# Semaphore ordering of the GpSimd setup phase (constants, dispatch-table filler, padding and tile-list state) in a fused GRU and top-2 MoE kernel

A Trainium2 kernel in raw Bass, reviewed for correctness before it was run.

## The reference

~~~python
import numpy as np
import jax
import jax.numpy as jnp
def _softmax(x, axis=-1):
    return jax.nn.softmax(x, axis=axis)
def _gelu(x):
    return jax.nn.gelu(x, approximate=True)
def _silu(x):
    return jax.nn.silu(x)
def _sigmoid(x):
    return jax.nn.sigmoid(x)
def _layernorm(x, axis=-1, eps=1e-05):
    m = jnp.mean(x, axis=axis, keepdims=True)
    v = jnp.var(x, axis=axis, keepdims=True)
    return (x - m) / jnp.sqrt(v + eps)
def _scatter_add(tgt, idx, src, axis=0):
    return tgt.at[idx].add(src)
def _segment_sum(src, seg, n):
    return jax.ops.segment_sum(src, seg, n)
kernel_name = 'mk_adaln_ffn_d1_seqx_r4_936328'
def setup_inputs(seed: int=0):
    np.random.seed(seed)
    _w = jnp.asarray
    def _rec_inputs():
        import jax
        import jax.numpy as jnp
        _rk = jax.random.key(seed)
        x = -1.394e-06 + 0.9999 * jax.random.normal(jax.random.fold_in(_rk, 1), (16, 256, 512), jnp.float32)
        _lenS = 256 - jax.random.randint(jax.random.fold_in(_rk, 7), (16,), 0, max(1, 256 // 4) + 1, jnp.int32)
        _lenS2 = 256 - jax.random.randint(jax.random.fold_in(_rk, 8), (16,), 0, max(1, 256 // 4) + 1, jnp.int32)
        cond_2048 = -0.00499425 + 1.0058 * jax.random.normal(jax.random.fold_in(_rk, 11), (16, 512), jnp.float32)
        return (x, cond_2048)
    x, cond_2048 = _rec_inputs()
    def _L0_cond_setup():
        import jax, jax.numpy as jnp
        import numpy as np
        B, T, D = (16, 128, 512)
        key = jax.random.key(seed)
        k0, k1, k2, k3 = jax.random.split(key, 4)
        scale = 1.0 / np.sqrt(D)
        return {'initial_state': jax.random.normal(k0, (B, D), jnp.float32), 'inputs': jax.random.normal(k1, (B, T, D), jnp.float32), 'W_ih': jax.random.normal(k2, (D, 3 * D), jnp.float32) * scale, 'W_hh': jax.random.normal(k3, (D, 3 * D), jnp.float32) * scale, 'b_ih': jnp.zeros((3 * D,), jnp.float32), 'b_hh': jnp.zeros((3 * D,), jnp.float32)}
    _L0_cond_all = _L0_cond_setup()
    _L0_cond_in = {k: v for k, v in _L0_cond_all.items() if k in ('W_ih', 'W_hh', 'b_ih', 'b_hh')}
    del _L0_cond_all
    def _L0_ffn_setup():
        import jax, jax.numpy as jnp
        import numpy as np
        TOP_K = 2
        key = jax.random.key(seed)
        ks = jax.random.split(key, 5)
        B, T, D, E, H = (4, 512, 512, 8, 352)
        s = 1.0 / np.sqrt(D)
        sh = 1.0 / np.sqrt(H)
        return {'x': jax.random.normal(ks[0], (B, T, D), dtype=jnp.float32), 'Wg': jax.random.normal(ks[1], (E, D), dtype=jnp.float32) * s, 'W1': jax.random.normal(ks[2], (E, H, D), dtype=jnp.float32) * s, 'W2': jax.random.normal(ks[3], (E, H, D), dtype=jnp.float32) * s, 'W3': jax.random.normal(ks[4], (E, D, H), dtype=jnp.float32) * sh}
    _L0_ffn_all = _L0_ffn_setup()
    _L0_ffn_in = {k: v for k, v in _L0_ffn_all.items() if k in ('Wg', 'W1', 'W2', 'W3')}
    del _L0_ffn_all
    return {'x': x, 'cond_2048': cond_2048, 'L0_cond_W_ih': _L0_cond_in['W_ih'], 'L0_cond_W_hh': _L0_cond_in['W_hh'], 'L0_cond_b_ih': _L0_cond_in['b_ih'], 'L0_cond_b_hh': _L0_cond_in['b_hh'], 'L0_ffn_Wg': _L0_ffn_in['Wg'], 'L0_ffn_W1': _L0_ffn_in['W1'], 'L0_ffn_W2': _L0_ffn_in['W2'], 'L0_ffn_W3': _L0_ffn_in['W3']}
def reference(x, cond_2048, L0_cond_W_ih, L0_cond_W_hh, L0_cond_b_ih, L0_cond_b_hh, L0_ffn_Wg, L0_ffn_W1, L0_ffn_W2, L0_ffn_W3):
    import jax
    import jax.numpy as jnp
    def _L0_cond_ref(initial_state, inputs, W_ih, W_hh, b_ih, b_hh):
        import jax, jax.numpy as jnp
        import numpy as np
        B, T, D = (16, 128, 512)
        def cell(h, x):
            gi = x @ W_ih + b_ih
            gh = h @ W_hh + b_hh
            i_r, i_z, i_n = jnp.split(gi, 3, axis=-1)
            h_r, h_z, h_n = jnp.split(gh, 3, axis=-1)
            r = jax.nn.sigmoid(i_r + h_r)
            z = jax.nn.sigmoid(i_z + h_z)
            n = jnp.tanh(i_n + r * h_n)
            h_new = (1.0 - z) * n + z * h
            return (h_new, h_new)
        xs = jnp.swapaxes(inputs, 0, 1)
        _, hs = jax.lax.scan(cell, initial_state, xs)
        return jnp.swapaxes(hs, 0, 1)
    def _L0_ffn_ref(x, Wg, W1, W2, W3):
        import jax, jax.numpy as jnp
        import numpy as np
        TOP_K = 2
        E = Wg.shape[0]
        scores = jnp.einsum('btd,ed->bte', x, Wg)
        topk_s, topk_i = jax.lax.top_k(scores, TOP_K)
        probs = jax.nn.softmax(topk_s, axis=-1)
        onehot = (topk_i[..., None] == jnp.arange(E)).astype(x.dtype)
        w = jnp.einsum('btk,btke->bte', probs, onehot)
        y = jnp.zeros_like(x)
        for e in range(E):
            h = jax.nn.silu(jnp.einsum('btd,hd->bth', x, W1[e])) * jnp.einsum('btd,hd->bth', x, W2[e])
            y = y + w[..., e:e + 1] * jnp.einsum('bth,dh->btd', h, W3[e])
        return y
    x = x + _L0_ffn_ref(_L0_cond_ref(cond_2048, x, L0_cond_W_ih, L0_cond_W_hh, L0_cond_b_ih, L0_cond_b_hh), L0_ffn_Wg, L0_ffn_W1, L0_ffn_W2, L0_ffn_W3)
    return x
_drawn_inputs = setup_inputs
def setup_inputs(seed=0):
    import zlib
    import numpy as np
    out = dict(_drawn_inputs(seed))
    spreads = {'L0_cond_b_ih': (0.0, 0.1), 'L0_cond_b_hh': (0.0, 0.323)}
    factors = {'cond_2048': 3.616}
    for name, (base, spread) in spreads.items():
        noise = np.random.default_rng([zlib.crc32(name.encode()), seed]).standard_normal(out[name].shape)
        drawn = base * np.exp(spread * noise) if base else spread * noise
        out[name] = jnp.asarray(drawn.astype(out[name].dtype))
    for name, factor in factors.items():
        out[name] = (out[name] * factor).astype(out[name].dtype)
    return out
~~~

## The kernel before

This version failed with a data race:

~~~text
RaceCondition: Single-core race (core 0)
WRITE(filler) without proper synchronization with prior op WRITE(filler) which is Pool instruction #11, but this WRITE is only synchronized with Pool instructions through #9.
Prior Instruction I-2817 :  PL Memset out=[dt.float32@filler_set:[[514, 128], [1, 514]]] mode=Const constant=0 
Current Instruction I-2818 :  PL Iota out=[dt.int32@filler_set:[[514, 128], [2, 257]]] pattern=[[0, 257], [0, 1]] base=1048576 channel_multiplier=0  update:S[list_ops]++1
~~~

Parts that the change does not touch are left out, as marked.

~~~python
from contextlib import ExitStack
import concourse.bass as bass
from concourse import mybir
F32 = mybir.dt.float32
F32R = mybir.dt.float32r
F16 = mybir.dt.float16
I32 = mybir.dt.int32
U32 = mybir.dt.uint32
ALU = mybir.AluOpType
ACT = mybir.ActivationFunctionType
AX_X = mybir.AxisListType.X
RMAX = bass.bass_isa.ReduceOp.max
P = 128
def gru_moe_kernel(nc, x_feat, x_tok, h0_feat, w_hh, b_feat, w_gate, w_units, w_inproj, out):
    CHUNKS, _, K, TOK = x_feat.shape
    B = h0_feat.shape[2]
    D = K * P
    M = 3 * K
    E = w_gate.shape[2]
    UNITS = w_units.shape[0]
    HE = UNITS * P // E
    WI = w_inproj.shape[0]
    MW = M // WI
    STEPS = TOK // B
    T = CHUNKS * STEPS
    NTOK = T * B
    GS = P // B
    GROUPS = NTOK // P
    CAP = NTOK
    SLOTS = CAP // P
    DUMMY = E * SLOTS
    TILES = (2 * NTOK + E * (P - 1)) // P
    FULL = -((E * (P - 1) - 2 * NTOK) // P)
    NOBODY = 1 << 20
    HB = 3
    PARTS = ((0, 0), (0, 1), (1, 0))
    assert GS == 8 and E == 8 and HE == 352 and TILES == 71 and FULL == 57
    FIRST = 48
    CYCLE = 4
    MAIN_TILES = (T - FIRST) // CYCLE
    PREP_STEP = 5
# ... lines 42 to 49 left out
    HALF = TOK // 2
# ... lines 51 to 53 left out
    HEAD = M
# ... lines 55 to 58 left out
    G_AT = {t: [] for t in range(T)}
# ... lines 60 to 79 left out
    LAST = GROUPS - 1
# ... lines 81 to 92 left out
    TR_NO = {b: n for n, b in enumerate([b for b in main + tail if b[0] in ("T", "R1")])}
    ROUTED_BEFORE_A, PIECES_BEFORE_B, BEFORE_PIECE = {}, {}, {}
    routed, in_bank, tile_b, tile_a = 0, [0, 0], 0, 0
    A_BEFORE_R = {}
# ... lines 97 to 110 left out
    GRU = "R_A R_B HN_A HN_B R_HN N_PRE Z_A Z_B N_H Z_NH H_HI H_NEW H_LO".split()
    FFN = "GATE HID MAG EXP UP_SCALE DOWN_SCALE HID_LO".split()
    ROUTE = "SCORE TOP INDEX INDEX_F HOT_0 HOT_1 PAIRS GAP RANK COUNT PICK POS POS_I BASE".split()
# ... lines 114 to 117 left out
    def route(g, name):
        return len(ROUTE) * g + ROUTE.index(name) + 1
    UP1, UP2, UPS = 0, 2 * K * HE, 4 * K * HE
    UPW = UPS + 8
    DNW = 2 * HB * D
    WCOLS = UPW + DNW
    RAW2, RAW3 = K * HE, 2 * K * HE
    with ExitStack() as ctx:
        def sb(name, shape, dt=F32):
            return ctx.enter_context(nc.sbuf_tensor(name, shape, dt))
        def ps(name, shape, dt=F32):
            return ctx.enter_context(nc.psum_tensor(name, shape, dt))
        def sem(name):
            return ctx.enter_context(nc.semaphore(name))
        square = sb("square", [P, 2, P])
        ident = sb("ident", [P, P], F16)
        earlier = sb("earlier", [P, P], F16)
# ... lines 135 to 137 left out
        row_no = sb("row_no", [P, 1])
        filler = sb("filler", [P, (DUMMY + 1) * 2])
        whh = sb("whh", [P, 2, K, M * P], F16)
        bias = sb("bias", [P, 2, M])
# ... lines 142 to 167 left out
        RAWCOLS = RAW3 + HB * D
# ... lines 169 to 177 left out
        ysc = part(2 * D).rearrange("p (b d) -> p b d", b=2)
        sig = part(HE)
        hid = part(HE)
        hidT = part(2 * HB * P // 2).bitcast(F16).rearrange("p (c t) -> p c t", t=P)
        hid16 = sb("hid16", [P, 2, HB * P], F16)
        junk = sb("junk", [P, MW * K * P], F16)
        asum = sb("asum", [P, 2])
# ... lines 185 to 202 left out
        RING = 8
        mt = sb("mt", [P, RING, 2])
        fill = sb("fill", [P, E])
        done = sb("done", [P, E])
        scan = sb("scan", [P, 4, 2 * E + 1])
        ahead = sb("ahead", [P, 1])
        mine = sb("mine", [P, E])
        fold = sb("fold", [P, E])
        taken = sb("taken", [P, 1])
        next_v = sb("next_v", [P, E])
        tiles = sb("tiles", [P, 1])
        tile_list = sb("tile_list", [P, GROUPS + 1], I32)
        prep_sum = sb("prep_sum", [P, 3])
# ... lines 216 to 218 left out
        h_tok = nc.dram_tensor("h_tok", [NTOK, 2 * D], F16, kind="Internal").ap()
        meta = nc.dram_tensor("meta", [(DUMMY + 1) * P, 2], F32, kind="Internal").ap()
        wscr = nc.dram_tensor("wscr", [E + 1, P, WCOLS], F16, kind="Internal").ap()
# ... lines 222 to 229 left out
        PIECE_BANKS = (gi_ps, b_ps)
# ... lines 231 to 286 left out
        SC_W, SC_H, SC_G, SC_PW, SC_PH, SC_PG, SC_IH, SC_INV, SC_GAP = range(9)
# ... lines 288 to 292 left out
            g, s = divmod(t, GS)
            return hlog[:, g % 2, :, :, s * B:(s + 1) * B]
        RAW_PARTS = ((0, RAW2), (RAW2, RAW3), (RAW3, RAWCOLS))
        raw_total = [0, 0]
        RAW_DMAS = []
        for e in range(E):
            raw_total[e % 2] += ((e + 1) * HE - 1) // P - e * HE // P + 1 + HB
            RAW_DMAS.append(16 * raw_total[e % 2])
        def raw_in(e, w):
            lo, hi = RAW_PARTS[w]
            return raws[e % 2][:, lo:hi]
        def split_out(w, i):
            at, size = ((UP1, UP2 // 2), (UP2, UP2 // 2), (UPW, DNW // 2))[w]
            return wbuf[:, 0, at + i * size:at + (i + 1) * size]
        def wi_raw(p):
            return raws[p // 2][:, p % 2 * (MW * K * P):(p % 2 + 1) * (MW * K * P)]
        N_BIAS, N_MAGS, N_SETUP = 2, 22, 37
        def count_of(j):
            return 16 * (j // 2 + 1)
        block = ctx.enter_context(nc.Block())
        @block.sync
        def _(sp):
            def load_x(c):
                sp.wait_ge(x_lo, c + 1)
                sp.dma_start(x_raw[:], x_feat[c]).then_inc(x_loaded, 16)
            def load_raw(e):
                raw, got = raws[e % 2], raw_loaded[e % 2]
                if e < 2:
                    sp.wait_ge(wi_lo, WI)
                    sp.wait_ge(consts, 2)
                else:
                    sp.wait_ge(prep_lo, 3 * (e - 1))
                up = raw[:, 0:RAW3].rearrange("p (w k h) -> p (w k) h", w=2, k=K)
                r = e * HE
                while r < (e + 1) * HE:
                    u, r0 = divmod(r, P)
                    n = min(P - r0, (e + 1) * HE - r)
                    sp.dma_start(up[:, :, r - e * HE:r - e * HE + n],
                                 w_units[u][:, 0:2 * K * P].rearrange("p (c h) -> p c h", h=P)[:, :, r0:r0 + n]
                                 ).then_inc(got, 16)
                    r += n
                rows = w_units.rearrange("u p n -> (u p) n")[:, 2 * K * P:3 * K * P]
                for b in range(HB):
                    n = min(P, HE - b * P)
                    sp.dma_start(raw[0:n, RAW3 + b * D:RAW3 + (b + 1) * D],
                                 rows[e * HE + b * P:e * HE + b * P + n]).then_inc(got, 16)
            def store_weights(e, w):
                sp.wait_ge(prep_lo, 3 * e + w + 1)
                lo, hi = ((UP1, UP2), (UP2, UPW), (UPW, WCOLS))[w]
                sp.dma_start(wscr[e][:, lo:hi], wbuf[:, 0, lo:hi]).then_inc(prep_stored, 16)
                if e == E - 1:
                    sp.dma_start(wscr[E][:, lo:hi], wbuf[:, 0, lo:hi]).then_inc(prep_stored, 16)
            def tile_of(j):
                g = stage(j)
                sp.wait_ge(list_ready, g + 1)
                return sp.value_load(tile_list[j:j + 1, g:g + 1], min_val=0, max_val=DUMMY)
            def load_meta(j, v):
                sp.wait_ge(meta_stored, 32 * (min(stage(j), LAST) + 1))
                if j >= RING:
                    sp.wait_ge(y_added, 16 * (j - RING + 1))
                sp.dma_start(mt[:, j % RING], meta[bass.ds(v * P, P), :]).then_inc(mt_loaded[j % RING], 16)
            def load_up(j, v):
                if j < 2:
                    sp.wait_ge(prep_stored, 16 * 3 * (E + 1))
                else:
                    sp.wait_ge(ffn_ops, ffn(j - 2, "DOWN_SCALE"))
                sp.dma_start(wbuf[:, j % 2, 0:UPW],
                             wscr[bass.ds(v >> 5, 1), :, 0:UPW].rearrange("o p n -> (o p) n")
                             ).then_inc(up_loaded[j % 2], 16)
            def load_dn(j, v):
                if j >= 2:
                    sp.wait_ge(d_mm, j - 1)
                sp.dma_start(wbuf[:, j % 2, UPW:WCOLS],
                             wscr[bass.ds(v >> 5, 1), :, UPW:WCOLS].rearrange("o p n -> (o p) n")
                             ).then_inc(dn_loaded[j % 2], 16)
            def turn_x(j):
                sp.wait_ge(x_gathered[j % 2], count_of(j))
                if j >= 2:
                    sp.wait_ge(b_mm, j - 1)
                sp.dma_start_transpose(xT[:, j % 2], xg[:, j % 2]).then_inc(x_turned[j % 2], 16)
            def store_rows(g):
                sp.wait_ge(tr_taken, TR_NO["R1", g] + 1)
                sp.dma_start(h_tok[g * P:(g + 1) * P], xrow[:]).then_inc(h_stored, 16)
            sp.dma_start(x_raw[:, :, 0:HALF], x_feat[0][:, :, 0:HALF]).then_inc(x_loaded, 16)
            sp.dma_start(h_now[:, 1], h0_feat).then_inc(small_loaded, 16)
            sp.dma_start(bias[:], b_feat).then_inc(small_loaded, 16)
            sp.dma_start(wg_raw[:], w_gate).then_inc(small_loaded, 16)
            for p in range(WI):
                sp.dma_start(wi_raw(p), w_inproj[p]).then_inc(wi_loaded[p], 16)
            for k in range(K):
                sp.dma_start(whh_raw[:, k], w_hh[:, k]).then_inc(whh_loaded[k], 16)
            sp.dma_start(x_raw[:, :, HALF:TOK], x_feat[0][:, :, HALF:TOK]).then_inc(xb_loaded, 16)
            load_raw(0)
            load_raw(1)
            load_x(1)
            sp.wait_ge(filled, 1)
            sp.dma_start(meta.rearrange("(p n) c -> p (n c)", p=P), filler[:]).then_inc(meta_filled, 16)
            for i in range(4):
                n = NTOK // 4
                sp.dma_start(out[i * n:(i + 1) * n], x_tok[i * n:(i + 1) * n]).then_inc(out_ready, 16)
            vs = {}
            for t in range(T):
                e, s = divmod(t - 6, PREP_STEP)
                if 0 <= e < E and s < 3:
                    store_weights(e, s)
                    if s == 2 and e + 2 < E:
                        load_raw(e + 2)
                if t % STEPS == 2 and t >= STEPS and t // STEPS + 2 < CHUNKS:
                    load_x(t // STEPS + 2)
                if t == FROM_1:
                    load_x(2)
                if t % GS == 3 and t >= GS:
                    store_rows(t // GS - 1)
                for j in range(TILES):
                    if t == base(j) - 6:
                        vs[j] = tile_of(j)
                        load_meta(j, vs[j])
                        load_up(j, vs[j])
                    if t == base(j) - 3:
                        turn_x(j)
                    if t == base(j) - 2:
                        load_dn(j, vs[j])
            store_rows(LAST)
            j = MAIN_TILES + 2
            vs[j] = tile_of(j)
            load_meta(j, vs[j])
            for j in range(MAIN_TILES, TILES):
                if j + 1 < TILES:
                    turn_x(j + 1)
                if j + 2 < TILES:
                    load_up(j + 2, vs[j + 2])
                if j + 3 < TILES:
                    vs[j + 3] = tile_of(j + 3)
                    load_meta(j + 3, vs[j + 3])
                if j + 1 < TILES:
                    load_dn(j + 1, vs[j + 1])
        @block.gpsimd
        def _(pool):
            G = nc.gpsimd
            n_list = [0]
            def chain(ins):
                n_list[0] += 1
                ins.then_inc(list_ops, 1)
                pool.wait_ge(list_ops, n_list[0])
            def gather(j):
                pool.wait_ge(mt_loaded[j % RING], 16 * (j // RING + 1))
                pool.wait_ge(h_stored, 16 * (min(stage(j), LAST) + 1))
                if j >= 2:
                    pool.wait_ge(x_turned[j % 2], count_of(j - 2))
                else:
                    pool.wait_ge(prep_lo, 3 * E)
                pool.indirect_dma_start(
                    out=xg[:, j % 2], out_offset=None, in_=h_tok,
                    in_offset=bass.IndirectOffsetOnAxis(ap=mt[:, j % RING, 0:1].bitcast(I32), axis=0),
                    bounds_check=NTOK - 1, oob_is_err=False).then_inc(x_gathered[j % 2], 16)
            def add_rows(j):
                pool.wait_ge(y_taken, j + 1)
                if j:
                    pool.wait_ge(y_added, 16 * j)
                else:
                    pool.wait_ge(out_ready, 64)
                pool.indirect_dma_start(
                    out=out, out_offset=bass.IndirectOffsetOnAxis(ap=mt[:, j % RING, 0:1].bitcast(I32), axis=0),
                    in_=ysc[:, j % 2], in_offset=None, compute_op=ALU.add,
                    bounds_check=NTOK - 1, oob_is_err=False).then_inc(y_added, 16)
            def append(g):
                pool.wait_ge(route_ops, route(g, "POS_I"))
                pool.wait_ge(probs, 2 * (g + 1))
                if g == 0:
                    pool.wait_ge(meta_filled, 16)
                for i in range(2):
                    pool.indirect_dma_start(
                        out=meta, out_offset=bass.IndirectOffsetOnAxis(ap=pos_i[:, i:i + 1], axis=0),
                        in_=meta_sb[:, g, i], in_offset=None,
                        bounds_check=DUMMY * P - 1, oob_is_err=False).then_inc(meta_stored, 16)
            def grow(g):
                grown = scan[:, 0, E + 1:2 * E + 1]
                if g < GROUPS:
                    pool.wait_ge(route_ops, route(g, "COUNT"))
                    chain(G.tensor_tensor(fill[:], fill[:], count[:], ALU.add))
                    chain(G.tensor_scalar(grown, fill[:], float(P), None, ALU.is_ge))
                    chain(G.tensor_scalar(done[:], grown, float(-P), None, ALU.mult))
                    chain(G.tensor_tensor(fill[:], fill[:], done[:], ALU.add))
                else:
                    chain(G.tensor_scalar(grown, fill[:], 0.0, None, ALU.is_gt))
                for i in range(3):
                    n = 1 << i
                    chain(G.tensor_tensor(scan[:, i + 1, E:2 * E], scan[:, i, E:2 * E],
                                          scan[:, i, E - n:2 * E - n], ALU.add))
                chain(G.tensor_tensor(ahead[:], row_no[:], tiles[:], ALU.subtract))
                chain(G.tensor_scalar(mine[:], scan[:, 3, E:2 * E], ahead[:, 0:1], None, ALU.is_equal))
                chain(G.tensor_tensor(mine[:], mine[:], grown, ALU.mult))
                chain(G.tensor_tensor(fold[:], mine[:], next_v[:], ALU.mult))
                for n in (4, 2, 1):
                    chain(G.tensor_tensor(fold[:, 0:n], fold[:, 0:n], fold[:, n:2 * n], ALU.add))
                chain(G.tensor_tensor(taken[:], taken[:], fold[:, 0:1], ALU.add))
                chain(G.tensor_tensor(tiles[:], tiles[:], scan[:, 3, 2 * E - 1:2 * E], ALU.add))
                chain(G.tensor_tensor(tiles[:], tiles[:], scan[:, 0, 2 * E:2 * E + 1], ALU.add))
                chain(G.tensor_tensor(next_v[:], next_v[:], grown, ALU.add))
                G.tensor_copy(tile_list[:, g:g + 1], taken[:]).then_inc(list_ready, 1)
            G.memset(square[:, 0], 0.0)
            G.memset(square[:, 1], 1.0)
            chain(G.iota(row_i[:], pattern=[[0, 1]], base=0, channel_multiplier=1))
            chain(G.affine_select(out=square[:, 0], in_=square[:, 0], compare_op=ALU.not_equal, fill=1.0,
                                  base=0, pattern=[[-1, P]], channel_multiplier=1))
            G.affine_select(out=square[:, 1], in_=square[:, 1], compare_op=ALU.is_gt, fill=0.0,
                            base=0, pattern=[[1, P]], channel_multiplier=-1).then_inc(consts, 1)
            G.memset(filler[:], 0.0)
            chain(G.iota(filler[:].rearrange("p (n c) -> p n c", c=2)[:, :, 0:1].bitcast(I32),
                         pattern=[[0, DUMMY + 1], [0, 1]], base=NOBODY, channel_multiplier=0))
            pool.sem_inc(filled, 1)
            for raw in raws:
                G.memset(raw[HE - (HB - 1) * P:P, RAW3 + (HB - 1) * D:RAW3 + HB * D], 0.0)
            G.memset(scan[:], 0.0)
            G.memset(fill[:], 0.0)
            G.memset(tiles[:], 0.0)
            G.memset(taken[:], float(DUMMY))
            chain(G.iota(meta_sb[:, :, :, 0:1].rearrange("p g i c -> p g (i c)").bitcast(I32),
                         pattern=[[P, GROUPS], [0, 2]], base=0, channel_multiplier=1))
            pool.sem_inc(consts, 1)
            pool.wait_ge(setup, N_MAGS)
            G.partition_all_reduce(mags[:, 7:10], mags[:, 4:7], P, RMAX).then_inc(max_ready, 1)
            for t in range(T):
                e, s = divmod(t - 2, PREP_STEP)
                if 0 <= e < E and s == 0:
                    pool.wait_ge(prep_mag, 3 * (e + 1))
                    if e:
                        pool.wait_ge(prep_scale, e)
                    G.partition_all_reduce(prep_max_sb[:], prep_sum[:], P, RMAX).then_inc(prep_max, 1)
                for j in range(TILES):
                    if t == base(j) - 4:
                        gather(j)
                if t % GS == 4 and t >= GS:
                    append(t // GS - 1)
                    grow(t // GS - 1)
                for j in range(TILES):
                    if t == base(j) + 7:
                        add_rows(j)
            gather(MAIN_TILES + 1)
            gather(MAIN_TILES + 2)
            append(LAST)
            grow(LAST)
            grow(GROUPS)
            add_rows(MAIN_TILES - 1)
            for j in range(MAIN_TILES, TILES):
                if j + 3 < TILES:
                    gather(j + 3)
                if j >= MAIN_TILES + 2:
                    add_rows(j - 2)
            add_rows(TILES - 2)
            add_rows(TILES - 1)
            pool.wait_ge(y_added, 16 * TILES)
        @block.scalar
        def _(act):
            S = nc.scalar
            def split_x(n, c, lo, hi):
                if n == 1:
                    act.wait_ge(xb_loaded, 16)
                else:
                    act.wait_ge(x_loaded, 16 * (c + 1))
                if c:
                    act.wait_ge(gi_mm, piece_no(c, 0))
                S.copy(x_split[:, 0, :, lo:hi], x_raw[:, :, lo:hi]).then_inc(x_hi, 1)
            def take_piece(n):
                p = pieces[n]
                act.wait_ge(gi_mm, n + 1)
                S.activation(gi[:, p.chunk % 2, p.m, p.lo:p.hi], PIECE_BANKS[p.bank][:, 0:p.hi - p.lo],
                             ACT.Identity, bias=gi_bias[:, p.m:p.m + 1]).then_inc(gi_taken, 1)
            def prep(t):
                e, s = divmod(t, PREP_STEP)
                if e < E and s < 3:
                    act.wait_ge(raw_loaded[e % 2], RAW_DMAS[e])
                    lo, hi = RAW_PARTS[s]
                    if e:
                        act.wait_ge(prep_max, e)
                    S.activation(junk[:, 0:hi - lo], raws[e % 2][:, lo:hi], ACT.Abs,
                                 accum_out=prep_sum[:, s:s + 1]).then_inc(prep_mag, 1)
                e, s = divmod(t - 4, PREP_STEP)
                if 0 <= e < E and s < 3:
                    lo, hi = RAW_PARTS[s]
                    act.wait_ge(prep_scale, e + 1)
                    if e:
                        act.wait_ge(prep_stored, 16 * (3 * (e - 1) + s + 1))
                    S.activation(split_out(s, 0), raw_in(e, s), ACT.Copy, scale=prep_sc[:, s:s + 1]
                                 ).then_inc(prep_hi, 1)
            def gru_acts(t):
                act.wait_ge(gru_ops, gru(t, "R_B"))
                S.activation(rs[:], rpre[:, 1], ACT.Sigmoid).then_inc(sig_r, 1)
                act.wait_ge(gru_ops, gru(t, "N_PRE"))
                S.activation(nt[:], npre[:], ACT.Tanh).then_inc(tanh_n, 1)
                act.wait_ge(gru_ops, gru(t, "Z_B"))
                S.activation(zs[:], zpre[:, 1], ACT.Sigmoid).then_inc(sig_z, 1)
            def gate_sigmoid(j):
                act.wait_ge(a_mm, j + 1)
                S.activation(sig[:], a_ps[:, 0:HE], ACT.Sigmoid, scale=inverse(j, 0)).then_inc(sig_a, 1)
            def magnitude(j):
                act.wait_ge(ffn_ops, ffn(j, "HID"))
                S.activation(junk[:, 0:HE], hid[:], ACT.Abs, accum_out=asum[:, j % 2:j % 2 + 1]
                             ).then_inc(hid_mag, 1)
            def hidden_hi(j):
                act.wait_ge(ffn_ops, ffn(j, "UP_SCALE"))
                if j:
                    act.wait_ge(tr_mm, TR_NO["T", j - 1] + 1)
                S.activation(hid16[:, 0, 0:HE], hid[:], ACT.Copy, scale=hscale[:, 0:1]).then_inc(hid_hi, 1)
            def take_turned(j):
                act.wait_ge(tr_mm, TR_NO["T", j] + 1)
                if j:
                    act.wait_ge(d_mm, j)
                S.copy(hidT[:].rearrange("p c t -> p (c t)"), tr_ps[:, 0:2 * HB * P]).then_inc(tr_taken, 1)
            def take_rows(g):
                act.wait_ge(tr_mm, TR_NO["R1", g] + 1)
                if g:
                    act.wait_ge(h_stored, 16 * g)
                S.copy(xrow[:], tr_ps[:]).then_inc(tr_taken, 1)
            def take_y(j):
                act.wait_ge(d_mm, j + 1)
                if j >= 2:
                    act.wait_ge(y_added, 16 * (j - 1))
                S.activation(ysc[:, j % 2], y_ps[:], ACT.Copy, scale=yscale[:, j % 2:j % 2 + 1]
                             ).then_inc(y_taken, 1)
            def probabilities(g):
                act.wait_ge(route_ops, route(g, "GAP"))
                for i in range(2):
                    S.activation(meta_sb[:, g, i, 1:2], gap[:], ACT.Sigmoid,
                                 scale=sc[:, SC_GAP + i:SC_GAP + i + 1]).then_inc(probs, 1)
            split_x(0, 0, 0, HALF)
            for p in range(WI):
                act.wait_ge(wi_loaded[p], 16)
                S.copy(wih[:, p, 0], wi_raw(p)).then_inc(wi_hi, 1)
            act.wait_ge(setup, N_BIAS)
            act.wait_ge(consts, 1)
            for k in range(K):
                act.wait_ge(whh_loaded[k], 16)
                S.activation(junk[:], whh_raw[:, k], ACT.Abs, accum_out=mags[:, k:k + 1]).then_inc(whh_mag, 1)
                for m in range(MW):
                    take_piece(k * MW + m)
            split_x(1, 0, HALF, TOK)
            for t in range(T):
                gru_acts(t)
                j, s = divmod(t - FIRST, CYCLE)
                if j >= 0:
                    if s == 0:
                        gate_sigmoid(j)
                        if j:
                            take_turned(j - 1)
                    elif s == 1:
                        magnitude(j)
                    elif s == 2:
                        hidden_hi(j)
                        if j:
                            take_y(j - 1)
                if t >= GS and t % GS == 2:
                    take_rows(t // GS - 1)
                if t >= GS and t % GS == 3:
                    probabilities(t // GS - 1)
                for n, i in G_AT[t]:
                    if i == pieces[n].halves - 1:
                        take_piece(n)
                prep(t)
                if t == M:
                    split_x(2, 1, 0, TOK)
                c = t // STEPS + 1
                if t >= STEPS and t % STEPS == 0 and c < CHUNKS:
                    split_x(c + 1, c, 0, TOK)
            take_rows(LAST)
            for j in range(MAIN_TILES, TILES):
                gate_sigmoid(j)
                if j > MAIN_TILES:
                    take_y(j - 2)
                else:
                    probabilities(LAST)
                take_turned(j - 1)
                magnitude(j)
                hidden_hi(j)
            take_y(TILES - 2)
            take_turned(TILES - 1)
            take_y(TILES - 1)
        @block.vector
        def _(dve):
            V = nc.vector
            n_setup = [0]
            def chain(ins):
                n_setup[0] += 1
                ins.then_inc(setup, 1)
                dve.wait_ge(setup, n_setup[0])
            def split_x(n, lo, hi):
                dve.wait_ge(x_hi, n + 1)
                V.tensor_tensor(x_split[:, 1, :, lo:hi], x_raw[:, :, lo:hi],
                                x_split[:, 0, :, lo:hi].bitcast(F32), ALU.subtract).then_inc(x_lo, 1)
            def split_wi(p):
                dve.wait_ge(wi_hi, p + 1)
                V.tensor_tensor(wih[:, p, 1], wi_raw(p), wih[:, p, 0].bitcast(F32), ALU.subtract
                                ).then_inc(wi_lo, 1)
            def powers(pw, s, mag):
                chain(V.tensor_scalar(mag, mag, 2.0 ** -40, None, ALU.max))
                chain(V.tensor_scalar(pw.bitcast(I32), mag.bitcast(I32), 0x7F800000, None, ALU.bitwise_and))
                chain(V.tensor_scalar(s.bitcast(I32), pw.bitcast(I32), -1.0, float((127 + 14 + 127) << 23),
                                      ALU.mult, ALU.add))
            def prep(t):
                e, s = divmod(t - 3, PREP_STEP)
                if 0 <= e < E and s == 0:
                    dve.wait_ge(prep_max, e + 1)
                    if e:
                        dve.wait_ge(prep_stored, 16 * (3 * (e - 1) + 2))
                    powers(prep_pw[:], prep_sc[:], prep_max_sb[:])
                    inv = wbuf[:, 0, UPS:UPW].bitcast(F32)
                    chain(V.tensor_scalar(inv[:, 0:2], prep_pw[:, 0:2], 2.0 ** -14, scale(SC_IH),
                                          ALU.mult, ALU.mult))
                    V.tensor_scalar(inv[:, 2:4], prep_pw[:, 2:3].to_broadcast([P, 2]), 2.0 ** -28, None,
                                    ALU.mult).then_inc(prep_scale, 1)
                e, s = divmod(t - 5, PREP_STEP)
                if 0 <= e < E and s < 3:
                    dve.wait_ge(prep_hi, 3 * e + s + 1)
                    V.scalar_tensor_tensor(out=split_out(s, 1), in0=raw_in(e, s), scalar=prep_sc[:, s:s + 1],
                                           in1=split_out(s, 0), op0=ALU.mult, op1=ALU.subtract
                                           ).then_inc(prep_lo, 1)
            def gru_step(t):
# ... lines 710 to 791 left out
            def gate(j):
                dve.wait_ge(sig_a, j + 1)
                ffn_op(j, "GATE", V.scalar_tensor_tensor(out=hid[:], in0=a_ps[:, 0:HE], scalar=inverse(j, 0),
                                                         in1=sig[:], op0=ALU.mult, op1=ALU.mult))
            def hidden(j):
                dve.wait_ge(b_mm, j + 1)
                ffn_op(j, "HID", V.scalar_tensor_tensor(out=hid[:], in0=b_ps[:, 0:HE], scalar=inverse(j, 1),
                                                        in1=hid[:], op0=ALU.mult, op1=ALU.mult))
            def hidden_scale(j):
# ... lines 801 to 805 left out
                ffn_op(j, "UP_SCALE", V.tensor_scalar(hscale[:].bitcast(I32), hexp[:].bitcast(I32), -1.0,
                                                      float((127 + 14 + 127) << 23), ALU.mult, ALU.add))
                if j >= 2:
                    dve.wait_ge(y_taken, j - 1)
                ffn_op(j, "DOWN_SCALE", V.tensor_scalar(yscale[:, j % 2:j % 2 + 1], hexp[:],
                                                        mt[:, j % RING, 1:2], inverse(j, 2), ALU.mult, ALU.mult))
            def hidden_lo(j):
                dve.wait_ge(hid_hi, j + 1)
                ffn_op(j, "HID_LO", V.scalar_tensor_tensor(out=hid16[:, 1, 0:HE], in0=hid[:], scalar=hscale[:, 0:1],
                                                           in1=hid16[:, 0, 0:HE], op0=ALU.mult, op1=ALU.subtract))
            dve.wait_ge(small_loaded, 48)
            chain(V.tensor_copy(gi_bias[:], bias[:, 0]))
# ... lines 818 to 820 left out
            for e in range(E):
                chain(V.memset(iota_e[:, e:e + 1], float(e)))
            chain(V.tensor_scalar(base_e[:], iota_e[:], float(CAP), None, ALU.mult))
            chain(V.tensor_scalar(next_v[:], iota_e[:], float(SLOTS), float(DUMMY), ALU.mult, ALU.subtract))
            chain(V.memset(hid16[:], 0.0))
            chain(V.memset(ones[:], 1.0))
            dve.wait_ge(consts, 1)
            chain(V.tensor_copy(ident[:], square[:, 0]))
            chain(V.tensor_copy(earlier[:], square[:, 1]))
            chain(V.tensor_copy(row_no[:], row_i[:]))
            chain(V.tensor_reduce(mags[:, 5:6], h_now[:, 1].rearrange("p k b -> p (k b)"), AX_X, ALU.max,
# ... lines 832 to 896 left out
        def _(pe):
# ... lines 898 to 909 left out
            def project(n, half):
                p = pieces[n]
                if half == 0:
                    pe.wait_ge(x_lo, p.chunk + 1 if p.chunk else 1 + (p.lo > 0))
                    if n < HEAD:
                        pe.wait_ge(wi_lo, p.m // MW + 1)
                    taken, tiles_b = BEFORE_PIECE[n] if n >= HEAD else (max(0, n - 1), 0)
                    if taken:
                        pe.wait_ge(gi_taken, taken)
                    if p.bank and tiles_b:
                        pe.wait_ge(ffn_ops, ffn(tiles_b - 1, "HID"))
# ... lines 921 to 931 left out
            def up(j, w):
# ... lines 933 to 939 left out
                else:
                    if j:
                        pe.wait_ge(ffn_ops, ffn(j - 1, "HID"))
                    if PIECES_BEFORE_B[j]:
                        pe.wait_ge(gi_taken, PIECES_BEFORE_B[j])
                dst = (a_ps, b_ps)[w][:, 0:HE]
                weights = wbuf[:, j % 2, w * UP2:(w + 1) * UP2].rearrange("p (i k h) -> p i k h", i=2, k=K)
                for i, (a, b) in enumerate(PARTS):
# ... lines 948 to 951 left out
            def turn_hidden(j):
# ... lines 953 to 955 left out
                for i in range(2):
                    for b in range(HB):
                        at = (i * HB + b) * P
                        mm = pe.transpose(tr_ps[:, at:at + P], hid16[:, i, b * P:(b + 1) * P], ident[:])
                mm.then_inc(tr_mm, 1)
            DOWN = [(i, b) for i in range(3) for b in range(HB)]
            def down(j, todo):
                if todo[0] == DOWN[0]:
                    pe.wait_ge(tr_taken, TR_NO["T", j] + 1)
                    pe.wait_ge(dn_loaded[j % 2], count_of(j))
                    if j:
                        pe.wait_ge(y_taken, j)
                weights = wbuf[:, j % 2, UPW:WCOLS].rearrange("p (i b d) -> p i b d", i=2, b=HB)
                for i, b in todo:
                    mm = pe.matmul(y_ps[:], hidT[:, PARTS[i][0] * HB + b], weights[:, PARTS[i][1], b],
                                   start=((i, b) == DOWN[0]), stop=((i, b) == DOWN[-1]))
                if todo[-1] == DOWN[-1]:
# ... lines 973 to 1027 left out
def kernel(x, cond_2048, L0_cond_W_ih, L0_cond_W_hh, L0_cond_b_ih, L0_cond_b_hh,
# ... lines 1029 to 1034 left out
    B, T, D = x.shape
    K, M = D // P, 3 * D // P
    E, H, _ = np.asarray(L0_ffn_W1).shape
    STEPS, WI = 32, 4
    CHUNKS, TOK = T // STEPS, STEPS * B
# ... lines 1040 to 1064 left out
    args = [nc.dram_tensor(f"in_{n}", a.shape, mb.dt.from_np(a.dtype), kind="ExternalInput").ap()
            for n, a in arrays.items()]
    y = nc.dram_tensor("out_y", (T * B, D), mb.dt.float32, kind="ExternalOutput").ap()
# ... lines 1068 to 1071 left out
~~~

## The change

The GpSimd prologue builds the identity and triangle masks, the filler for the dispatch table, the zero padding of the raw expert weights and the starting state of the running tile list. Each memset in it now goes through `chain`, which increments `list_ops` on completion and makes GpSimd wait for that count. Every later GpSimd instruction that rewrites or reads those bytes therefore starts after the write has landed. The rest of the pipeline keeps its schedule: GRU steps overlapped with weight preparation, routing and expert tiles.

~~~diff
--- before.py
+++ after.py
@@ -489,25 +489,25 @@
                 chain(G.tensor_tensor(tiles[:], tiles[:], scan[:, 3, 2 * E - 1:2 * E], ALU.add))
                 chain(G.tensor_tensor(tiles[:], tiles[:], scan[:, 0, 2 * E:2 * E + 1], ALU.add))
                 chain(G.tensor_tensor(next_v[:], next_v[:], grown, ALU.add))
                 G.tensor_copy(tile_list[:, g:g + 1], taken[:]).then_inc(list_ready, 1)
-            G.memset(square[:, 0], 0.0)
-            G.memset(square[:, 1], 1.0)
+            chain(G.memset(square[:, 0], 0.0))
+            chain(G.memset(square[:, 1], 1.0))
             chain(G.iota(row_i[:], pattern=[[0, 1]], base=0, channel_multiplier=1))
             chain(G.affine_select(out=square[:, 0], in_=square[:, 0], compare_op=ALU.not_equal, fill=1.0,
                                   base=0, pattern=[[-1, P]], channel_multiplier=1))
             G.affine_select(out=square[:, 1], in_=square[:, 1], compare_op=ALU.is_gt, fill=0.0,
                             base=0, pattern=[[1, P]], channel_multiplier=-1).then_inc(consts, 1)
-            G.memset(filler[:], 0.0)
+            chain(G.memset(filler[:], 0.0))
             chain(G.iota(filler[:].rearrange("p (n c) -> p n c", c=2)[:, :, 0:1].bitcast(I32),
                          pattern=[[0, DUMMY + 1], [0, 1]], base=NOBODY, channel_multiplier=0))
             pool.sem_inc(filled, 1)
             for raw in raws:
-                G.memset(raw[HE - (HB - 1) * P:P, RAW3 + (HB - 1) * D:RAW3 + HB * D], 0.0)
-            G.memset(scan[:], 0.0)
-            G.memset(fill[:], 0.0)
-            G.memset(tiles[:], 0.0)
-            G.memset(taken[:], float(DUMMY))
+                chain(G.memset(raw[HE - (HB - 1) * P:P, RAW3 + (HB - 1) * D:RAW3 + HB * D], 0.0))
+            chain(G.memset(scan[:], 0.0))
+            chain(G.memset(fill[:], 0.0))
+            chain(G.memset(tiles[:], 0.0))
+            chain(G.memset(taken[:], float(DUMMY)))
             chain(G.iota(meta_sb[:, :, :, 0:1].rearrange("p g i c -> p g (i c)").bitcast(I32),
                          pattern=[[P, GROUPS], [0, 2]], base=0, channel_multiplier=1))
             pool.sem_inc(consts, 1)
             pool.wait_ge(setup, N_MAGS)
~~~

## The check

The check is the build for the chip, then a run in the instruction-level simulator with its race detector on. The run must end, and the outputs must be finite and agree with the reference within bounds. The ways it can end:

A. it passes
B. a data race: two accesses to the same memory (SBUF, PSUM or DRAM) that nothing orders, a PSUM bank conflict among them
C. a semaphore race: a wait that different increments can meet, or an increment or clear that is not ordered with a wait and can change what the wait sees
D. deadlock or hang: instructions wait on each other for ever, whether the build finds the cycle, the simulator stops, or the run times out
E. NaN or inf turns up in an output or on the way
F. wrong values: finite, but they differ from the reference by more than the check allows
G. a read of memory that was never written or still holds another tile's data, or an access out of bounds
H. the build refuses the kernel: no space, an operand or instruction that the hardware rules do not allow, or a check of the builder such as low-precision accumulation
I. the chip stops the program with an error

## The review, before the run

**The reported race.** `chain(G.memset(filler[:], 0.0))` increments `list_ops` and waits before the iota writes the even words of `filler`. The iota is chained too, so `pool.sem_inc(filled, 1)` follows both writes. SP waits on `filled` before its DMA into `meta`, and `append(0)` waits `meta_filled` 16. Closed.

**Counts.** Only `chain` increments `list_ops`, and it waits on its own running `n_list`. Extra links in the prologue shift every later target equally, including those in `grow`. The GpSimd prologue waits on no other engine until `setup >= N_MAGS`, so the new waits cannot close a cycle.

**Other prologue buffers.**
- `square`: both memsets precede the selects. The unchained second select carries `consts` 1, after GpSimd has waited for the first select. DVE reads after `consts` 1. Safe.
- `consts` 2: `sem_inc` follows chained instructions issued after that select, so the two increments are ordered.
- `raw` padding: partitions 96–127, columns 3840–4351. `wi_raw` uses columns 0–3071, so the early loads do not overlap. `load_raw(0)` and `load_raw(1)` wait `consts` 2.
- `scan`, `fill`, `tiles`, `taken`: written before the first `grow`. `next_v` and `row_no` come from DVE setup operations, apparently within the first 22 that GpSimd waits for.

**Tile list.**
- Each expert gains at most 128 rows per group, so at most one tile is completed per expert per group.
- Three shifted adds over columns 8–15 give the exclusive prefix; `tiles` then gains columns 15 and 16.
- `tile_list` columns are distinct per group. The unchained `tensor_copy` from `taken` is covered by the next chained operations before `taken` changes.
- Tile 51 needs 30 groups. `grow(29)` runs at step 244 and SP asks at 246. Tile 53 needs 31 groups: 252 against 254. Tiles from 57 on use the flush.

**Reuse.**
- `mt` waits `y_added` of tile j−8. `xg` waits `x_turned` of j−2. `ysc` waits `y_added` of j−2.
- Accumulating DMAs into `out` are serialised by `y_added`, and the first waits `out_ready` 64.
- `prep_sum` and `prep_max_sb` are guarded by `prep_max` and `prep_scale`.
- `junk` is rewritten on ScalarE, but waits through DVE or PE lie between uses.

**Tail.** `gather(53)` and `gather(54)` precede the last append. `add_rows(51)` needs `take_y(51)`, issued in ScalarE's turn 53. That needs `turn_x(53)`, which SP issues before anything depending on that add. No cycle found.

**Uninitialised reads and numerics.** Tiles 0 and 1 are full, so both `xg` slots hold finite data before any partial tile. Padding rows carry probability 0 and an out-of-range index. `wscr[E]` is written in all three parts. The arithmetic is untouched.

**Least trust: `prep_stored`.** The three stores of one expert can be in flight together, yet ScalarE waits `16 * (3 * (e - 1) + s + 1)` and DVE waits `16 * (3 * (e - 1) + 2)`. The Trainium skill's "DMA: Bandwidth & Descriptors" warns that a later DMA's partial increments can satisfy an earlier DMA's count. Most other streams use one semaphore per slot or wait for a total. The stores are issued from one queue a step apart, so real timing favours the intended order, but no wait enforces it.

The second doubt is DRAM. `gather` reads `h_tok` while a later group's rows may be stored, and `load_meta` reads `meta` beside later scatters. The addresses really touched are disjoint. A detector that took whole tensors would object.

The omitted DVE routing code must also protect `count` and `pos_i` until GpSimd has used them; the excerpt does not show this. The failure came so early in the GpSimd stream that it says little about later code.

Chances: A 47%, B 22%, C 10%, D 6%, E 2%, F 8%, G 2%, H 2%, I 1%.

Forecast: A

## The result

The version failed with a semaphore race.

~~~text
SemaphoreRace: DVE (I-8549) waits for semaphore $129 prep_stored >= 32, which can be met by SP (I-91) (incremented it to 16), SP (I-93) (incremented it to 32) and also by SP (I-93) (incremented it to 32), SP (I-95) (incremented it to 48): on hardware the wait may pass after either.
~~~

## The repair

A later version passed the same check. Against the failing version:

~~~diff
--- before.py
+++ after.py
@@ -246,19 +246,19 @@
         wi_hi = sem("wi_hi")
         wi_lo = sem("wi_lo")
         x_hi = sem("x_hi")
         x_lo = sem("x_lo")
         prep_mag = sem("prep_mag")
         prep_max = sem("prep_max")
         prep_scale = sem("prep_scale")
         prep_hi = sem("prep_hi")
         prep_lo = sem("prep_lo")
-        prep_stored = sem("prep_stored")
+        prep_stored = [sem(f"prep_stored_{w}") for w in range(3)]
         gi_mm = sem("gi_mm")
         gi_taken = sem("gi_taken")
         gh_ready = sem("gh_ready")
         gru_ops = sem("gru_ops")
         sig_r = sem("sig_r")
         sig_z = sem("sig_z")
         tanh_n = sem("tanh_n")
         tr_mm = sem("tr_mm")
         tr_taken = sem("tr_taken")
@@ -333,33 +333,34 @@
                     r += n
                 rows = w_units.rearrange("u p n -> (u p) n")[:, 2 * K * P:3 * K * P]
                 for b in range(HB):
                     n = min(P, HE - b * P)
                     sp.dma_start(raw[0:n, RAW3 + b * D:RAW3 + (b + 1) * D],
                                  rows[e * HE + b * P:e * HE + b * P + n]).then_inc(got, 16)
             def store_weights(e, w):
                 sp.wait_ge(prep_lo, 3 * e + w + 1)
                 lo, hi = ((UP1, UP2), (UP2, UPW), (UPW, WCOLS))[w]
-                sp.dma_start(wscr[e][:, lo:hi], wbuf[:, 0, lo:hi]).then_inc(prep_stored, 16)
+                sp.dma_start(wscr[e][:, lo:hi], wbuf[:, 0, lo:hi]).then_inc(prep_stored[w], 16)
                 if e == E - 1:
-                    sp.dma_start(wscr[E][:, lo:hi], wbuf[:, 0, lo:hi]).then_inc(prep_stored, 16)
+                    sp.dma_start(wscr[E][:, lo:hi], wbuf[:, 0, lo:hi]).then_inc(prep_stored[w], 16)
             def tile_of(j):
                 g = stage(j)
                 sp.wait_ge(list_ready, g + 1)
                 return sp.value_load(tile_list[j:j + 1, g:g + 1], min_val=0, max_val=DUMMY)
             def load_meta(j, v):
                 sp.wait_ge(meta_stored, 32 * (min(stage(j), LAST) + 1))
                 if j >= RING:
                     sp.wait_ge(y_added, 16 * (j - RING + 1))
                 sp.dma_start(mt[:, j % RING], meta[bass.ds(v * P, P), :]).then_inc(mt_loaded[j % RING], 16)
             def load_up(j, v):
                 if j < 2:
-                    sp.wait_ge(prep_stored, 16 * 3 * (E + 1))
+                    for w in range(3):
+                        sp.wait_ge(prep_stored[w], 16 * (E + 1))
                 else:
                     sp.wait_ge(ffn_ops, ffn(j - 2, "DOWN_SCALE"))
                 sp.dma_start(wbuf[:, j % 2, 0:UPW],
                              wscr[bass.ds(v >> 5, 1), :, 0:UPW].rearrange("o p n -> (o p) n")
                              ).then_inc(up_loaded[j % 2], 16)
             def load_dn(j, v):
                 if j >= 2:
                     sp.wait_ge(d_mm, j - 1)
                 sp.dma_start(wbuf[:, j % 2, UPW:WCOLS],
@@ -401,24 +402,26 @@
                     load_x(t // STEPS + 2)
                 if t == FROM_1:
                     load_x(2)
                 if t % GS == 3 and t >= GS:
                     store_rows(t // GS - 1)
                 for j in range(TILES):
                     if t == base(j) - 6:
                         vs[j] = tile_of(j)
                         load_meta(j, vs[j])
+                    if t == base(j) - 4:
                         load_up(j, vs[j])
                     if t == base(j) - 3:
                         turn_x(j)
                     if t == base(j) - 2:
                         load_dn(j, vs[j])
             store_rows(LAST)
+            load_up(MAIN_TILES + 1, vs[MAIN_TILES + 1])
             j = MAIN_TILES + 2
             vs[j] = tile_of(j)
             load_meta(j, vs[j])
             for j in range(MAIN_TILES, TILES):
                 if j + 1 < TILES:
                     turn_x(j + 1)
                 if j + 2 < TILES:
                     load_up(j + 2, vs[j + 2])
                 if j + 3 < TILES:
@@ -430,27 +433,28 @@
         def _(pool):
             G = nc.gpsimd
             n_list = [0]
             def chain(ins):
                 n_list[0] += 1
                 ins.then_inc(list_ops, 1)
                 pool.wait_ge(list_ops, n_list[0])
             def gather(j):
                 pool.wait_ge(mt_loaded[j % RING], 16 * (j // RING + 1))
-                pool.wait_ge(h_stored, 16 * (min(stage(j), LAST) + 1))
+                there = min(stage(j), LAST) + 1
+                pool.wait_ge(h_stored, 16 * there)
                 if j >= 2:
                     pool.wait_ge(x_turned[j % 2], count_of(j - 2))
                 else:
                     pool.wait_ge(prep_lo, 3 * E)
                 pool.indirect_dma_start(
-                    out=xg[:, j % 2], out_offset=None, in_=h_tok,
+                    out=xg[:, j % 2], out_offset=None, in_=h_tok[0:there * P],
                     in_offset=bass.IndirectOffsetOnAxis(ap=mt[:, j % RING, 0:1].bitcast(I32), axis=0),
-                    bounds_check=NTOK - 1, oob_is_err=False).then_inc(x_gathered[j % 2], 16)
+                    bounds_check=there * P - 1, oob_is_err=False).then_inc(x_gathered[j % 2], 16)
             def add_rows(j):
                 pool.wait_ge(y_taken, j + 1)
                 if j:
                     pool.wait_ge(y_added, 16 * j)
                 else:
                     pool.wait_ge(out_ready, 64)
                 pool.indirect_dma_start(
                     out=out, out_offset=bass.IndirectOffsetOnAxis(ap=mt[:, j % RING, 0:1].bitcast(I32), axis=0),
                     in_=ysc[:, j % 2], in_offset=None, compute_op=ALU.add,
@@ -566,19 +570,19 @@
                     if e:
                         act.wait_ge(prep_max, e)
                     S.activation(junk[:, 0:hi - lo], raws[e % 2][:, lo:hi], ACT.Abs,
                                  accum_out=prep_sum[:, s:s + 1]).then_inc(prep_mag, 1)
                 e, s = divmod(t - 4, PREP_STEP)
                 if 0 <= e < E and s < 3:
                     lo, hi = RAW_PARTS[s]
                     act.wait_ge(prep_scale, e + 1)
                     if e:
-                        act.wait_ge(prep_stored, 16 * (3 * (e - 1) + s + 1))
+                        act.wait_ge(prep_stored[s], 16 * e)
                     S.activation(split_out(s, 0), raw_in(e, s), ACT.Copy, scale=prep_sc[:, s:s + 1]
                                  ).then_inc(prep_hi, 1)
             def gru_acts(t):
                 act.wait_ge(gru_ops, gru(t, "R_B"))
                 S.activation(rs[:], rpre[:, 1], ACT.Sigmoid).then_inc(sig_r, 1)
                 act.wait_ge(gru_ops, gru(t, "N_PRE"))
                 S.activation(nt[:], npre[:], ACT.Tanh).then_inc(tanh_n, 1)
                 act.wait_ge(gru_ops, gru(t, "Z_B"))
                 S.activation(zs[:], zpre[:, 1], ACT.Sigmoid).then_inc(sig_z, 1)
@@ -687,19 +691,19 @@
                 chain(V.tensor_scalar(mag, mag, 2.0 ** -40, None, ALU.max))
                 chain(V.tensor_scalar(pw.bitcast(I32), mag.bitcast(I32), 0x7F800000, None, ALU.bitwise_and))
                 chain(V.tensor_scalar(s.bitcast(I32), pw.bitcast(I32), -1.0, float((127 + 14 + 127) << 23),
                                       ALU.mult, ALU.add))
             def prep(t):
                 e, s = divmod(t - 3, PREP_STEP)
                 if 0 <= e < E and s == 0:
                     dve.wait_ge(prep_max, e + 1)
                     if e:
-                        dve.wait_ge(prep_stored, 16 * (3 * (e - 1) + 2))
+                        dve.wait_ge(prep_stored[1], 16 * e)
                     powers(prep_pw[:], prep_sc[:], prep_max_sb[:])
                     inv = wbuf[:, 0, UPS:UPW].bitcast(F32)
                     chain(V.tensor_scalar(inv[:, 0:2], prep_pw[:, 0:2], 2.0 ** -14, scale(SC_IH),
                                           ALU.mult, ALU.mult))
                     V.tensor_scalar(inv[:, 2:4], prep_pw[:, 2:3].to_broadcast([P, 2]), 2.0 ** -28, None,
                                     ALU.mult).then_inc(prep_scale, 1)
                 e, s = divmod(t - 5, PREP_STEP)
                 if 0 <= e < E and s < 3:
                     dve.wait_ge(prep_hi, 3 * e + s + 1)
@@ -904,19 +908,19 @@
                         m = first + j
                         for k in range(K):
                             for i in range(2):
                                 mm = pe.matmul(dst[:, j], whh[:, i, k, m * P:(m + 1) * P], h[:, k],
                                                start=(k == 0 and i == 0), stop=(k == K - 1 and i == 1))
                     mm.then_inc(gh_ready, 1)
             def project(n, half):
                 p = pieces[n]
                 if half == 0:
-                    pe.wait_ge(x_lo, p.chunk + 1 if p.chunk else 1 + (p.lo > 0))
+                    pe.wait_ge(x_lo, p.chunk + 2 if p.chunk else 1 + (p.lo > 0))
                     if n < HEAD:
                         pe.wait_ge(wi_lo, p.m // MW + 1)
                     taken, tiles_b = BEFORE_PIECE[n] if n >= HEAD else (max(0, n - 1), 0)
                     if taken:
                         pe.wait_ge(gi_taken, taken)
                     if p.bank and tiles_b:
                         pe.wait_ge(ffn_ops, ffn(tiles_b - 1, "HID"))
                 dst = PIECE_BANKS[p.bank][:, 0:p.hi - p.lo]
                 row, j = divmod(p.m, MW)
~~~

## Which parts matter

Each of these was run through the same check:

- only the part of the repair at lines 410 to 416 (from `load_up(j, vs[j])`) of the failing version: failed with a semaphore race, as before
- only the part of the repair at lines 439 to 439 (from `pool.wait_ge(h_stored, 16 * (min(stage(j), LAST) + 1))`) of the failing version: failed with a semaphore race, as before
- the repair without its part at lines 410 to 416 (from `load_up(j, vs[j])`) of the failing version: deadlocked ("DeadlockException: Deadlock detected! / simulate(): machine quiescent with 16 timeline(s) still parked — deadlock: /   core 0 I-23057: parked on SemWait { wait: SyncWait { sync_type: semaphore, id: 163, ant_name: Some("x_turned_0"), wait_mode: sem_ge_imm, wait_value: Some(16), wait_reg: None }, receive_overhead_ns: 12 }")

## Why

**Where the fault sits.** The fault is in `prep_stored`, one semaphore shared by every weight store. `store_weights` waits only on `prep_lo >= 3 * e + w + 1`. It then issues its DMA with `.then_inc(prep_stored, 16)`. It has no direct wait for an earlier store to finish.

**How the message arises.**
- For expert 0, SP issues parts 0, 1 and 2 at its steps t = 6, 7 and 8 (`divmod(t - 6, PREP_STEP)`). In order they raise the semaphore to 16, 32 and 48. These are the values the tool gives for I-91, I-93 and I-95.
- DVE reaches `dve.wait_ge(prep_stored, 16 * (3 * (e - 1) + 2))` for e = 1 at t = 8 (`divmod(t - 3, PREP_STEP)`). The target is 16 * 2 = 32, meaning that parts 0 and 1 are stored.
- DVE has already issued its own `prep_lo` increments 1 to 3 at t = 5, 6 and 7, so nothing stops SP from having part 2 in flight.
- The count 32 can therefore be made up partly of part 2's increments while part 1 is unfinished. That is the ambiguity the tool reports.

The wait protects `wbuf[:, 0, UPS:UPW]`. DVE rewrites it with expert 1's inverse scales, and part 1's store (`UP2` to `UPW`) still reads it.

ScalarE's wait `16 * (3 * (e - 1) + s + 1)` has the same form. For e = 1, s = 2 it wants 48, while part 0 of expert 1 may already be in flight. That is from reading; the tool named only the DVE wait.

**What the change did.** Chaining the memsets removed the reported `filler` race. None of its lines touch `prep_stored`, whose code is the same in both versions.

**What removes the fault.** The repair gives each part its own semaphore (`prep_stored_{w}`), with waits `prep_stored[s]` and `prep_stored[1]` at `16 * e`. Store (e, w) needs `prep_lo` 3e+w+1. That comes from DVE only after ScalarE's activation for (e, w), which itself waits `prep_stored[w] >= 16 * e`. No later store on that semaphore can be in flight at a wait, so this is a cure. `load_up` still waits for the full total, now 16 * 9 on each semaphore.

**A second fault behind it.** The move of `load_up` cannot remove the race: applied alone, it failed as before. The repair without it deadlocked. The definition of `base` is left out, but ScalarE's `divmod(t - FIRST, CYCLE)` suggests base(0) = 48.

On that reading, SP reaches `load_up(0)` at t = 42. By then it has issued 21 + 4 = 25 of the 27 stores. The last two, part 2 of expert 7, come in SP's own code at t = 43. SP waits for increments it would issue later itself, and `turn_x(0)` at t = 45 is never issued. The printed waiter on `x_turned_0 >= 16` is downstream of that.

Moving the call to `base(j) - 4` puts it at t = 44. Tile 53's call then falls at t = 256, outside the loop, hence the explicit `load_up(MAIN_TILES + 1, ...)`.

**Other lines of the repair.**
- Of the `gather` narrowing, only the rewritten `h_stored` wait at line 439 was run alone. It keeps the same count, and it failed as before. No run isolates the narrowed `in_` and `bounds_check`, so none shows whether they are needed.
- `p.chunk + 2` corrects a count. Chunk 0 is split in two halves, so chunk c is ready at `x_lo` = c + 2, and the old wait for chunk 1 was met by chunk 0's second half. No run isolates it.

The semaphore change alone was not run.

## On a chip

Yes, it could do harm: if some DMA engines finish part 2 while another still has part 1 to read, DVE can overwrite the scales too early and `wscr[0]` can receive expert 1's values in some partitions. This rests on the code and on the Trainium skill's "DMA: Bandwidth & Descriptors", which says that a later DMA's early engine completions can fill the count, and reports stale data from a shared semaphore on trn2. No chip run of this kernel is shown.

## The review in hindsight

The review named the cause. Under "Least trust" it quoted both waits, said the three stores can be in flight together, and cited the rule on partial increments. It then set this aside with "real timing favours the intended order, but no wait enforces it", and forecast A with 10% on C. Likely timing does not answer a check that asks which increments can meet a wait. The second half of its own sentence was the answer.

It also passed over two other places. "No cycle found" covered the tail only. Under "Uninitialised reads and numerics" it noted that "`wscr[E]` is written in all three parts" without asking when. SP's stores end at t = 43, `load_up` wants all 27 stores, and its call stands at `base(j) - 6`. With FIRST = 48 that was worth counting, although `base` itself is left out.

The wait `p.chunk + 1 if p.chunk else 1 + (p.lo > 0)` in `project` was not mentioned. Beside `split_x(2, 1, 0, TOK)` it is one increment short.

## What to carry to other kernels

When several DMAs on one semaphore can be in flight, a wait for less than everything that can have been issued by then may be met by the wrong DMA, even on one queue. For each such wait, list the DMAs that can have been issued by then; if their sum exceeds the target, consider a semaphore for each reused buffer, and make the same list for each of those. When an engine waits for a total of its own DMAs, count how many it has issued at that point in its own code. A fix for the first reported race says nothing about faults that the checker had not yet reached.
